# Layer-norm statistics: combining the bn_stats halves with batched vector arithmetic in place of bn_aggr, with matching epsilon and semaphore changes

A Trainium2 kernel in raw Bass, reviewed for correctness before it was run.

## The reference

~~~python
import numpy as np
import jax
import jax.numpy as jnp
def _softmax(x, axis=-1):
    return jax.nn.softmax(x, axis=axis)
def _gelu(x):
    return jax.nn.gelu(x, approximate=True)
def _silu(x):
    return jax.nn.silu(x)
def _sigmoid(x):
    return jax.nn.sigmoid(x)
def _layernorm(x, axis=-1, eps=1e-05):
    m = jnp.mean(x, axis=axis, keepdims=True)
    v = jnp.var(x, axis=axis, keepdims=True)
    return (x - m) / jnp.sqrt(v + eps)
def _scatter_add(tgt, idx, src, axis=0):
    return tgt.at[idx].add(src)
def _segment_sum(src, seg, n):
    return jax.ops.segment_sum(src, seg, n)
kernel_name = 'mk_prb_d1_jaxref_r4_488456'
def setup_inputs(seed: int=0):
    np.random.seed(seed)
    _w = jnp.asarray
    def _L0_attn_setup():
        import jax, jax.numpy as jnp
        import numpy as np
        B, L, D = (4, 1024, 256)
        LN_EPS = 1e-05
        SCAN_EPS = 1e-08
        key = jax.random.key(seed)
        ks = jax.random.split(key, 5)
        s = 1.0 / np.sqrt(D)
        return {'X': jax.random.normal(ks[0], (B, L, D), dtype=jnp.float32), 'Wa': jax.random.normal(ks[1], (D, D), dtype=jnp.float32) * s, 'ba': jnp.zeros((D,), dtype=jnp.float32), 'Wb': jax.random.normal(ks[2], (D, D), dtype=jnp.float32) * s, 'bb': jnp.zeros((D,), dtype=jnp.float32), 'Wc': jax.random.normal(ks[3], (D, D), dtype=jnp.float32) * s, 'bc': jnp.zeros((D,), dtype=jnp.float32), 'gamma': jnp.ones((D,), dtype=jnp.float32), 'beta': jnp.zeros((D,), dtype=jnp.float32), 'h0': jax.random.normal(ks[4], (1, D), dtype=jnp.float32)}
    _L0_attn_in = _L0_attn_setup()
    def _L0_ffn_setup():
        import jax, jax.numpy as jnp
        import numpy as np
        EMB = 256
        FF = 4 * EMB
        def _ternary(w):
            scale = jnp.maximum(jnp.mean(jnp.abs(w)), 1e-08)
            w_t = jnp.clip(jnp.round(w / scale), -1.0, 1.0)
            return w + jax.lax.stop_gradient(w_t - w)
        key = jax.random.key(seed)
        kx, k1, k2, kb1, kb2 = jax.random.split(key, 5)
        x = jax.random.normal(kx, (4, 512, EMB), dtype=jnp.float32)
        lim1 = 1.0 / np.sqrt(EMB)
        lim2 = 1.0 / np.sqrt(FF)
        W1 = jax.random.uniform(k1, (FF, EMB), jnp.float32, -lim1, lim1)
        b1 = jax.random.uniform(kb1, (FF,), jnp.float32, -lim1, lim1)
        W2 = jax.random.uniform(k2, (EMB, FF), jnp.float32, -lim2, lim2)
        b2 = jax.random.uniform(kb2, (EMB,), jnp.float32, -lim2, lim2)
        return {'x': x, 'W1': W1, 'b1': b1, 'W2': W2, 'b2': b2}
    _L0_ffn_in = _L0_ffn_setup()
    _d = {'L0_attn_X': _L0_attn_in['X'], 'L0_attn_Wa': _L0_attn_in['Wa'], 'L0_attn_ba': _L0_attn_in['ba'], 'L0_attn_Wb': _L0_attn_in['Wb'], 'L0_attn_bb': _L0_attn_in['bb'], 'L0_attn_Wc': _L0_attn_in['Wc'], 'L0_attn_bc': _L0_attn_in['bc'], 'L0_attn_gamma': _L0_attn_in['gamma'], 'L0_attn_beta': _L0_attn_in['beta'], 'L0_attn_h0': _L0_attn_in['h0'], 'L0_ffn_W1': _L0_ffn_in['W1'], 'L0_ffn_b1': _L0_ffn_in['b1'], 'L0_ffn_W2': _L0_ffn_in['W2'], 'L0_ffn_b2': _L0_ffn_in['b2']}
    _x0 = _d['L0_attn_X']
    _d['L0_attn_X'] = jax.random.normal(jax.random.fold_in(jax.random.key(seed), 1), (4, 1024, 256), dtype=_x0.dtype)
    del _x0
    return _d
def reference(L0_attn_X, L0_attn_Wa, L0_attn_ba, L0_attn_Wb, L0_attn_bb, L0_attn_Wc, L0_attn_bc, L0_attn_gamma, L0_attn_beta, L0_attn_h0, L0_ffn_W1, L0_ffn_b1, L0_ffn_W2, L0_ffn_b2):
    def _L0_attn_ref(X, Wa, ba, Wb, bb, Wc, bc, gamma, beta, h0):
        import jax, jax.numpy as jnp
        import numpy as np
        B, L, D = (4, 1024, 256)
        LN_EPS = 1e-05
        SCAN_EPS = 1e-08
        mu = jnp.mean(X, axis=-1, keepdims=True)
        var = jnp.mean(jnp.square(X - mu), axis=-1, keepdims=True)
        Z = (X - mu) * jax.lax.rsqrt(var + LN_EPS) * gamma + beta
        A = jax.nn.sigmoid(jnp.einsum('bld,ed->ble', Z, Wa) + ba)
        P = jnp.cumprod(A, axis=1)
        Bx = jnp.einsum('bld,ed->ble', Z, Wb) + bb
        S = jnp.cumsum(Bx / (P + SCAN_EPS), axis=1)
        h = P * (h0[:, None, :] + S)
        C = jnp.einsum('bld,ed->ble', Z, Wc) + bc
        return C * h + X
    def _L0_ffn_ref(x, W1, b1, W2, b2):
        import jax, jax.numpy as jnp
        import numpy as np
        EMB = 256
        FF = 4 * EMB
        def _ternary(w):
            scale = jnp.maximum(jnp.mean(jnp.abs(w)), 1e-08)
            w_t = jnp.clip(jnp.round(w / scale), -1.0, 1.0)
            return w + jax.lax.stop_gradient(w_t - w)
        h = jnp.einsum('bsd,fd->bsf', x, _ternary(W1)) + b1
        h = jax.nn.gelu(h, approximate=False)
        out = jnp.einsum('bsf,df->bsd', h, _ternary(W2)) + b2
        return out
    x = L0_attn_X
    xn = _layernorm(x, axis=-1)
    x = x + _L0_attn_ref(xn, L0_attn_Wa, L0_attn_ba, L0_attn_Wb, L0_attn_bb, L0_attn_Wc, L0_attn_bc, L0_attn_gamma, L0_attn_beta, L0_attn_h0) + _L0_ffn_ref(xn, L0_ffn_W1, L0_ffn_b1, L0_ffn_W2, L0_ffn_b2)
    return x
_drawn_inputs = setup_inputs
def setup_inputs(seed=0):
    import zlib
    import numpy as np
    out = dict(_drawn_inputs(seed))
    spreads = {'L0_attn_ba': (0.0, 0.8),
     'L0_attn_bb': (0.0, 2.0),
     'L0_attn_bc': (0.0, 2.0),
     'L0_attn_gamma': (1.0, 0.6),
     'L0_attn_beta': (0.0, 0.8)}
    factors = {'L0_attn_Wa': 8.0,
     'L0_attn_Wb': 8.0,
     'L0_attn_Wc': 8.0,
     'L0_attn_h0': 39.373,
     'L0_ffn_b1': 24.272,
     'L0_ffn_b2': 64.0}
    for name, (base, spread) in spreads.items():
        noise = np.random.default_rng([zlib.crc32(name.encode()), seed]).standard_normal(out[name].shape)
        drawn = base * np.exp(spread * noise) if base else spread * noise
        out[name] = jnp.asarray(drawn.astype(out[name].dtype))
    for name, factor in factors.items():
        out[name] = (out[name] * factor).astype(out[name].dtype)
    return out
~~~

## The kernel before

This version passed the check below.

~~~python
from contextlib import ExitStack
import concourse.bass as bass
from concourse import mybir
P = 128
ALU = mybir.AluOpType
ACT = mybir.ActivationFunctionType
F32 = mybir.dt.float32
F16 = mybir.dt.float16
LN_EPS = 1e-5
SCAN_EPS = 1e-8
TERNARY_EPS = 1e-8
ROW_SCALE = 2.0**10
WEIGHT_SCALE = 2.0**6
PROJ_SCALE = ROW_SCALE * WEIGHT_SCALE
G_BUFFERS = 4
def build(nc, X, Wa, ba, Wb, bb, Wc, bc, gamma, beta, h0, W1, b1, W2, b2, out):
    TILES, L, D = X.shape
    FF = W1.shape[0]
    SUBS = L // P
    KB = D // P
    FB = FF // P
    HALF = L // 2
    NPROJ = 3 * KB
    BN = 6
    assert L == 1024 and KB == 2 and FB == 8 and TILES >= 3
    PROJ_BIAS, GAMMA, BETA, STATE0, B2 = 0, NPROJ, NPROJ + KB, NPROJ + 2 * KB, NPROJ + 3 * KB
    B1 = NPROJ + 4 * KB
    NPAR = B1 + FB
    x_rows = X.rearrange("b (s p) d -> p b s d", p=P)
    out_rows = out.rearrange("b (s p) d -> p b s d", p=P)
    with ExitStack() as ctx:
        def sb(name, shape, dt=F32):
            return ctx.enter_context(nc.sbuf_tensor(name, shape, dt))
        def sem(name):
            return ctx.enter_context(nc.semaphore(name))
        slot = [ctx.enter_context(nc.psum_tensor(f"slot{i}", [P, L], F32)) for i in range(4)]
        rows = sb("rows", [P, TILES * SUBS * D])
        xn = sb("xn", [P, SUBS, D])
        zn = sb("zn", [P, SUBS, D])
        x_hi = sb("x_hi", [P, KB, L], F16)
        x_lo = sb("x_lo", [P, KB, L], F16)
        z_hi = sb("z_hi", [P, KB, L], F16)
        z_lo = sb("z_lo", [P, KB, L], F16)
        decay = sb("decay", [P, KB, L])
        inverse = sb("inverse", [P, KB, L])
        state = sb("state", [P, KB, L])
        zeros = sb("zeros", [P, L])
        gelu = sb("gelu", [P, G_BUFFERS, L])
        g_hi = sb("g_hi", [P, FB, L], F16)
        g_lo = sb("g_lo", [P, FB, L], F16)
        bn = sb("bn", [P, SUBS, BN])
        moments = sb("moments", [P, SUBS, 2])
        scalars = sb("scalars", [P, 5, SUBS])
        var_eps, rstd, var_n, var_n_eps, rstd_n = (scalars[:, i, :] for i in range(5))
        minus_half = sb("minus_half", [P, SUBS])
        ident = sb("ident", [P, P])
        ident16 = sb("ident16", [P, P], F16)
        averager = sb("averager", [P, P])
        par_rows = sb("par_rows", [NPAR, P])
        par = sb("par", [P, NPAR])
        bias_proj = sb("bias_proj", [P, NPROJ])
        bias_scaled = sb("bias_scaled", [P, NPROJ])
        gamma_scaled = sb("gamma_scaled", [P, KB])
        state0_scaled = sb("state0_scaled", [P, KB])
        w_proj = sb("w_proj", [P, NPROJ, D])
        wT_raw = sb("wT_raw", [P, KB, NPROJ * P])
        wT_scaled = sb("wT_scaled", [P, KB, NPROJ * P])
        w_hi = sb("w_hi", [P, KB, NPROJ * P], F16)
        w_lo = sb("w_lo", [P, KB, NPROJ * P], F16)
        w1_rows = g_hi[:, 0:4, :].rearrange("p a b -> p (a b)").bitcast(F32)
        w2_rows = g_hi[:, 4:8, :].rearrange("p a b -> p (a b)").bitcast(F32)
        w1_tern = g_lo[:, 0:2, :].rearrange("p a b -> p (a b)")
        w2_tern = g_lo[:, 2:4, :].rearrange("p a b -> p (a b)")
        negatives = g_lo[:, 4:8, :].rearrange("p (m a) b -> p m (a b)", m=2)
        magnitudes = gelu[:, 0:2, :].rearrange("p a b -> p (a b)")
        abs_sums = sb("abs_sums", [P, 2])
        threshold = sb("threshold", [P, 2])
        minus_threshold = sb("minus_threshold", [P, 2])
        w1T = sb("w1T", [P, KB, FF], F16)
        w2T = sb("w2T", [P, FB, D], F16)
        x_loaded = sem("x_loaded")
        par_loaded = sem("par_loaded")
        proj_loaded = sem("proj_loaded")
        w1_loaded = sem("w1_loaded")
        w2_loaded = sem("w2_loaded")
        out_stored = sem("out_stored")
        pool_consts = sem("pool_consts")
        ident_started = sem("ident_started")
        ident_made = sem("ident_made")
        ident16_made = sem("ident16_made")
        par_turned = sem("par_turned")
        par_ready = sem("par_ready")
        par_scaled = sem("par_scaled")
        proj_turned = sem("proj_turned")
        proj_scaled = sem("proj_scaled")
        proj_raw = sem("proj_raw")
        proj_hi = sem("proj_hi")
        proj_lo = sem("proj_lo")
        beta_applied = sem("beta_applied")
        bias_summed = sem("bias_summed")
        bias_ready = sem("bias_ready")
        abs_summed = sem("abs_summed")
        mean_abs = sem("mean_abs")
        mean_floored = sem("mean_floored")
        threshold_ready = sem("threshold_ready")
        negatives_ready = sem("negatives_ready")
        ternary_ready = sem("ternary_ready")
        ternary_turned = sem("ternary_turned")
        ternary_placed = sem("ternary_placed")
        bn_done = sem("bn_done")
        moments_done = sem("moments_done")
        scalars_done = sem("scalars_done")
        xn_done = sem("xn_done")
        zn_done = sem("zn_done")
        residual_done = sem("residual_done")
        z_turned = sem("z_turned")
        x_turned = sem("x_turned")
        z_hi_done = sem("z_hi_done")
        z_lo_done = sem("z_lo_done")
        x_hi_done = sem("x_hi_done")
        x_lo_done = sem("x_lo_done")
        gate_summed = sem("gate_summed")
        gate_done = sem("gate_done")
        in_summed = sem("in_summed")
        read_summed = sem("read_summed")
        decay_done = sem("decay_done")
        shifted_done = sem("shifted_done")
        inverse_done = sem("inverse_done")
        term_done = sem("term_done")
        sum_done = sem("sum_done")
        state_done = sem("state_done")
        read_done = sem("read_done")
        up_summed = sem("up_summed")
        gelu_done = sem("gelu_done")
        g_hi_done = sem("g_hi_done")
        g_lo_done = sem("g_lo_done")
        down_summed = sem("down_summed")
        mixed_done = sem("mixed_done")
        out_turned = sem("out_turned")
        out_done = sem("out_done")
        block = ctx.enter_context(nc.Block())
        def tile_rows(t, first, n):
            return rows[:, bass.ds(t * (SUBS * D) + first * D, n * D)]
        @block.sync
        def _(sp):
            for t in range(TILES):
                if t > 0:
                    sp.wait_ge(x_loaded, 16 * t)
                sp.dma_start(tile_rows(t, 0, SUBS).rearrange("p (s d) -> p s d", d=D),
                             x_rows[:, t]).then_inc(x_loaded, 16)
            with sp.Fori(0, TILES) as t:
                for half in range(2):
                    sp.wait_ge(out_done, t * 2 + half + 1)
                    n = SUBS // 2
                    sp.dma_start(out_rows[:, bass.ds(t, 1), half * n:(half + 1) * n, :],
                                 tile_rows(t, half * n, n).rearrange("p (b s d) -> p b s d", b=1, d=D)
                                 ).then_inc(out_stored, 16)
            sp.wait_ge(out_stored, 16 * 2 * TILES)
        @block.gpsimd
        def _(pool):
            nc.gpsimd.memset(ident[:], 0.0).then_inc(ident_started, 1)
            pool.wait_ge(ident_started, 1)
            nc.gpsimd.affine_select(out=ident[:], in_=ident[:], compare_op=ALU.not_equal, fill=1.0,
                                    base=0, pattern=[[-1, P]], channel_multiplier=1).then_inc(ident_made, 1)
            nc.gpsimd.memset(minus_half[:], -0.5).then_inc(pool_consts, 1)
            nc.gpsimd.memset(averager[:], 1.0 / (FF * D)).then_inc(pool_consts, 1)
            nc.gpsimd.memset(zeros[:], 0.0).then_inc(pool_consts, 1)
            def norm_scalars(t):
                n = 6 * t
                var = moments[:, :, 1]
                pool.wait_ge(moments_done, SUBS * t + SUBS)
                nc.gpsimd.tensor_scalar(var_eps, var, LN_EPS, 1.0, ALU.add, ALU.mult).then_inc(scalars_done, 1)
                pool.wait_ge(scalars_done, n + 1)
                nc.gpsimd.tensor_tensor(rstd, var_eps, minus_half[:], ALU.pow).then_inc(scalars_done, 1)
                pool.wait_ge(scalars_done, n + 2)
                nc.gpsimd.tensor_tensor(var_n, var, rstd, ALU.mult).then_inc(scalars_done, 1)
                pool.wait_ge(scalars_done, n + 3)
                nc.gpsimd.tensor_tensor(var_n_eps, var_n, rstd, ALU.mult).then_inc(scalars_done, 1)
                pool.wait_ge(scalars_done, n + 4)
                nc.gpsimd.tensor_scalar(var_n, var_n_eps, LN_EPS, 1.0, ALU.add, ALU.mult).then_inc(scalars_done, 1)
                pool.wait_ge(scalars_done, n + 5)
                nc.gpsimd.tensor_tensor(rstd_n, var_n, minus_half[:], ALU.pow).then_inc(scalars_done, 1)
            def residuals(t):
                for half in range(2):
                    n = SUBS // 2
                    pool.wait_ge(xn_done, SUBS * t + n * (half + 1))
                    r = tile_rows(t, half * n, n)
                    nc.gpsimd.tensor_tensor(r, r, xn[:, half * n:(half + 1) * n, :].rearrange("p s d -> p (s d)"),
                                            ALU.add).then_inc(residual_done, 1)
            def tile(t, last):
                if not last:
                    norm_scalars(t + 1)
                for f in range(FB):
                    pool.wait_ge(g_hi_done, FB * t + f + 1)
                    nc.gpsimd.tensor_tensor(g_lo[:, f, :], gelu[:, f % G_BUFFERS, :], g_hi[:, f, :],
                                            ALU.subtract).then_inc(g_lo_done, 1)
                if not last:
                    residuals(t + 1)
            norm_scalars(0)
            residuals(0)
            tile(0, False)
            with pool.Fori(1, TILES - 1) as t:
                tile(t, False)
            tile(TILES - 1, True)
        @block.scalar
        def _(act):
            for at, v in ((PROJ_BIAS, ba), (PROJ_BIAS + KB, bb), (PROJ_BIAS + 2 * KB, bc), (GAMMA, gamma),
                          (BETA, beta), (STATE0, h0.rearrange("a d -> (a d)")), (B2, b2), (B1, b1)):
                n = v.shape[0] // P
                act.dma_start(par_rows[at:at + n, :], v.rearrange("(k p) -> k p", p=P)).then_inc(par_loaded, 16)
            for i, w in enumerate((Wa, Wb, Wc)):
                act.dma_start(w_proj[:, i * KB:(i + 1) * KB, :],
                              w.rearrange("(k p) d -> p k d", p=P)).then_inc(proj_loaded, 16)
            act.dma_start(w1_rows.rearrange("p (f d) -> p f d", d=D),
                          W1.rearrange("(f p) d -> p f d", p=P)).then_inc(w1_loaded, 16)
            act.dma_start(w2_rows.rearrange("p (k f) -> p k f", f=FF),
                          W2.rearrange("(k p) f -> p k f", p=P)).then_inc(w2_loaded, 16)
            act.wait_ge(ident_made, 1)
            nc.scalar.copy(ident16[:], ident[:]).then_inc(ident16_made, 1)
            def second_norm(t):
                act.wait_ge(scalars_done, 6 * t + 6)
                for s in range(SUBS):
                    act.wait_ge(xn_done, SUBS * t + s + 1)
                    nc.scalar.mul(zn[:, s, :], xn[:, s, :], rstd_n[:, s:s + 1]).then_inc(zn_done, 1)
            def high_part(t, k, turned, hi, done):
                act.wait_ge(turned, KB * t + k + 1)
                nc.scalar.activation(hi[:, k, :], slot[2 + k][:], ACT.Copy, scale=ROW_SCALE).then_inc(done, 1)
            second_norm(0)
            for k in range(KB):
                act.wait_ge(proj_scaled, k + 1)
                nc.scalar.copy(wT_raw[:, k, :], slot[k][:, 0:NPROJ * P]).then_inc(proj_raw, 1)
                nc.scalar.copy(w_hi[:, k, :], wT_scaled[:, k, :]).then_inc(proj_hi, 1)
            for k in range(KB):
                high_part(0, k, z_turned, z_hi, z_hi_done)
            for m, (w, loaded) in enumerate(((w1_rows, w1_loaded), (w2_rows, w2_loaded))):
                act.wait_ge(loaded, 16)
                if m:
                    act.wait_ge(abs_summed, m)
                nc.scalar.activation(magnitudes, w, ACT.Abs, accum_out=abs_sums[:, m:m + 1]).then_inc(abs_summed, 1)
            for k in range(KB):
                high_part(0, k, x_turned, x_hi, x_hi_done)
            def tile(t, last):
                for e in range(KB):
                    act.wait_ge(gate_summed, KB * t + e + 1)
                    nc.scalar.activation(decay[:, e, :], slot[2 + e][:], ACT.Sigmoid, bias=bias_proj[:, e:e + 1],
                                         scale=1.0 / PROJ_SCALE).then_inc(gate_done, 1)
                def g_high(f):
                    act.wait_ge(gelu_done, FB * t + f + 1)
                    nc.scalar.copy(g_hi[:, f, :], gelu[:, f % G_BUFFERS, :]).then_inc(g_hi_done, 1)
                for f in range(FB):
                    act.wait_ge(up_summed, FB * t + f + 1)
                    if f >= G_BUFFERS:
                        act.wait_ge(g_lo_done, FB * t + f - G_BUFFERS + 1)
                    nc.scalar.activation(gelu[:, f % G_BUFFERS, :], slot[(2 + f) % 4][:], ACT.Gelu,
                                         bias=par[:, B1 + f:B1 + f + 1], scale=1.0 / ROW_SCALE).then_inc(gelu_done, 1)
                    if f >= 1:
                        g_high(f - 1)
                g_high(FB - 1)
                if not last:
                    second_norm(t + 1)
                    for k in range(KB):
                        high_part(t + 1, k, z_turned, z_hi, z_hi_done)
                    for k in range(KB):
                        high_part(t + 1, k, x_turned, x_hi, x_hi_done)
            act.wait_ge(bias_ready, 1)
            tile(0, False)
            with act.Fori(1, TILES - 1) as t:
                tile(t, False)
            tile(TILES - 1, True)
        @block.tensor
        def _(pe):
            def turn_norm(t, k, src, produced, turned):
                if produced is not None:
                    pe.wait_ge(produced, SUBS * t + SUBS)
                for s in range(SUBS):
                    mm = nc.tensor.transpose(slot[2 + k][:, s * P:(s + 1) * P], src[:, s, k * P:(k + 1) * P], ident[:])
                mm.then_inc(turned, 1)
            def project(dst, j, summed):
                passes = [(w, z, k) for w, z in ((w_hi, z_hi), (w_hi, z_lo), (w_lo, z_hi)) for k in range(KB)]
                for n, (w, z, k) in enumerate(passes):
                    for half in range(2):
                        c = slice(half * HALF, (half + 1) * HALF)
                        mm = nc.tensor.matmul(dst[:, c], w[:, k, j * P:(j + 1) * P], z[:, k, c],
                                              start=(n == 0), stop=(n == len(passes) - 1))
                mm.then_inc(summed, 1)
            pe.wait_ge(ident_made, 1)
            pe.wait_ge(par_loaded, 16 * 8)
            nc.tensor.transpose(slot[0][:, 0:NPAR], par_rows[:], ident[0:NPAR, 0:NPAR]).then_inc(par_turned, 1)
            pe.wait_ge(proj_loaded, 16 * 3)
            pe.wait_ge(par_ready, 1)
            for k in range(KB):
                for j in range(NPROJ):
                    mm = nc.tensor.transpose(slot[k][:, j * P:(j + 1) * P], w_proj[:, j, k * P:(k + 1) * P], ident[:])
                mm.then_inc(proj_turned, 1)
            for k in range(KB):
                turn_norm(0, k, zn, zn_done, z_turned)
            pe.wait_ge(proj_raw, KB)
            for j in range(NPROJ):
                for k in range(KB):
                    mm = nc.tensor.matmul(slot[0][:, j:j + 1], wT_raw[:, k, j * P:(j + 1) * P],
                                          par[:, BETA + k:BETA + k + 1], start=(k == 0), stop=(k == KB - 1))
            mm.then_inc(beta_applied, 1)
            pe.wait_ge(pool_consts, 2)
            pe.wait_ge(abs_summed, 2)
            nc.tensor.matmul(slot[1][:, 0:2], averager[:], abs_sums[:], start=True, stop=True).then_inc(mean_abs, 1)
            for k in range(KB):
                pe.wait_ge(z_lo_done, k + 1)
                turn_norm(0, k, xn, None, x_turned)
            pe.wait_ge(ident16_made, 1)
            pe.wait_ge(bias_summed, 1)
            pe.wait_ge(ternary_ready, 1)
            w1_out, w2_out = slot[0][:].bitcast(F16), slot[1][:].bitcast(F16)
            for k in range(KB):
                for f in range(FB):
                    mm = nc.tensor.transpose(w1_out[:, k * FF + f * P:k * FF + (f + 1) * P],
                                             w1_tern[:, f * D + k * P:f * D + (k + 1) * P], ident16[:])
            mm.then_inc(ternary_turned, 1)
            pe.wait_ge(ternary_ready, 2)
            for f in range(FB):
                for k in range(KB):
                    mm = nc.tensor.transpose(w2_out[:, f * D + k * P:f * D + (k + 1) * P],
                                             w2_tern[:, k * FF + f * P:k * FF + (f + 1) * P], ident16[:])
            mm.then_inc(ternary_turned, 1)
            pe.wait_ge(proj_lo, KB)
            def turn_out(t, half):
                pe.wait_ge(mixed_done, KB * t + KB)
                for s in range(SUBS // 2):
                    for e in range(KB):
                        tok = (half * (SUBS // 2) + s) * P
                        mm = nc.tensor.transpose(slot[half][:, s * D + e * P:s * D + (e + 1) * P],
                                                 state[:, e, tok:tok + P], ident[:])
                mm.then_inc(out_turned, 1)
            def down(t, k):
                for f in range(FB):
                    pe.wait_ge(g_lo_done, FB * t + f + 1)
                    for g in (g_hi, g_lo):
                        for half in range(2):
                            c = slice(half * HALF, (half + 1) * HALF)
                            mm = nc.tensor.matmul(slot[k][:, c], w2T[:, f, k * P:(k + 1) * P], g[:, f, c],
                                                  start=(f == 0 and g is g_hi), stop=(f == FB - 1 and g is g_lo))
                mm.then_inc(down_summed, 1)
            def tile(t, first, last):
                for e in range(KB):
                    pe.wait_ge(z_lo_done, KB * t + KB)
                    pe.wait_ge(x_lo_done, KB * t + e + 1)
                    project(slot[2 + e], e, gate_summed)
                if not first:
                    for half in range(2):
                        turn_out(t - 1, half)
                else:
                    pe.wait_ge(ternary_placed, 2)
                pe.wait_ge(x_lo_done, KB * t + KB)
                for f in range(FB):
                    if f < 2:
                        pe.wait_ge(gate_done, KB * t + f + 1)
                    elif f < 4:
                        if not first:
                            pe.wait_ge(out_done, 2 * t - 2 + (f - 2) + 1)
                    else:
                        pe.wait_ge(gelu_done, FB * t + f - 4 + 1)
                    dst = slot[(2 + f) % 4]
                    for k in range(KB):
                        for n, xs in enumerate((x_hi, x_lo)):
                            for half in range(2):
                                c = slice(half * HALF, (half + 1) * HALF)
                                mm = nc.tensor.matmul(dst[:, c], w1T[:, k, f * P:(f + 1) * P], xs[:, k, c],
                                                      start=(k == 0 and n == 0), stop=(k == KB - 1 and n == 1))
                    mm.then_inc(up_summed, 1)
                for e in range(KB):
                    pe.wait_ge(gelu_done, FB * t + 5 + 2 * e)
                    project(slot[2 - 2 * e], KB + e, in_summed)
                    pe.wait_ge(gelu_done, FB * t + 6 + 2 * e)
                    project(slot[3 - 2 * e], 2 * KB + e, read_summed)
                if not last:
                    pe.wait_ge(term_done, KB * t + 1)
                    turn_norm(t + 1, 0, zn, zn_done, z_turned)
                    pe.wait_ge(read_done, KB * t + 1)
                    turn_norm(t + 1, 1, zn, zn_done, z_turned)
                pe.wait_ge(term_done, KB * t + 2)
                down(t, 0)
                if not last:
                    for k in range(KB):
                        pe.wait_ge(z_lo_done, KB * t + KB + k + 1)
                        turn_norm(t + 1, k, xn, None, x_turned)
                pe.wait_ge(read_done, KB * t + 2)
                down(t, 1)
            tile(0, True, False)
            with pe.Fori(1, TILES - 1) as t:
                tile(t, False, False)
            tile(TILES - 1, False, True)
            for half in range(2):
                turn_out(TILES - 1, half)
        @block.vector
        def _(dve):
            def statistics(t):
                dve.wait_ge(x_loaded, 16 * t + 16)
                for s in range(SUBS):
                    nc.vector.bn_stats(bn[:, s, :], tile_rows(t, s, 1)).then_inc(bn_done, 1)
                for s in range(SUBS):
                    dve.wait_ge(bn_done, SUBS * t + s + 1)
                    nc.vector.bn_aggr(moments[:, s, :], bn[:, s, :]).then_inc(moments_done, 1)
            def first_norm(t):
                dve.wait_ge(scalars_done, 6 * t + 2)
                for s in range(SUBS):
                    nc.vector.tensor_scalar(xn[:, s, :], tile_rows(t, s, 1), moments[:, s, 0:1], rstd[:, s:s + 1],
                                            ALU.subtract, ALU.mult).then_inc(xn_done, 1)
            def low_part(t, k, hi_done, hi, lo, done):
                dve.wait_ge(hi_done, KB * t + k + 1)
                nc.vector.scalar_tensor_tensor(lo[:, k, :], slot[2 + k][:], ROW_SCALE, hi[:, k, :],
                                               ALU.mult, ALU.subtract).then_inc(done, 1)
            statistics(0)
            dve.wait_ge(par_turned, 1)
            nc.vector.tensor_copy(par[:], slot[0][:, 0:NPAR]).then_inc(par_ready, 1)
            dve.wait_ge(par_ready, 1)
            nc.vector.tensor_scalar(gamma_scaled[:], par[:, GAMMA:GAMMA + KB], WEIGHT_SCALE, None,
                                    ALU.mult).then_inc(par_scaled, 1)
            nc.vector.tensor_scalar(state0_scaled[:], par[:, STATE0:STATE0 + KB], 1.0 / PROJ_SCALE, None,
                                    ALU.mult).then_inc(par_scaled, 1)
            first_norm(0)
            dve.wait_ge(par_scaled, 1)
            for k in range(KB):
                dve.wait_ge(proj_turned, k + 1)
                nc.vector.tensor_scalar(wT_scaled[:, k, :], slot[k][:, 0:NPROJ * P], gamma_scaled[:, k:k + 1], None,
                                        ALU.mult).then_inc(proj_scaled, 1)
            for k in range(KB):
                dve.wait_ge(proj_hi, k + 1)
                nc.vector.tensor_tensor(w_lo[:, k, :], wT_scaled[:, k, :], w_hi[:, k, :],
                                        ALU.subtract).then_inc(proj_lo, 1)
            for k in range(KB):
                low_part(0, k, z_hi_done, z_hi, z_lo, z_lo_done)
            dve.wait_ge(beta_applied, 1)
            nc.vector.tensor_tensor(bias_proj[:], slot[0][:, 0:NPROJ], par[:, PROJ_BIAS:PROJ_BIAS + NPROJ],
                                    ALU.add).then_inc(bias_summed, 1)
            dve.wait_ge(bias_summed, 1)
            nc.vector.tensor_scalar(bias_scaled[:], bias_proj[:], PROJ_SCALE, None, ALU.mult).then_inc(bias_ready, 1)
            dve.wait_ge(mean_abs, 1)
            nc.vector.tensor_scalar(threshold[:], slot[1][:, 0:2], TERNARY_EPS, 0.5,
                                    ALU.max, ALU.mult).then_inc(mean_floored, 1)
            dve.wait_ge(mean_floored, 1)
            nc.vector.tensor_scalar(minus_threshold[:], threshold[:], -1.0, None, ALU.mult).then_inc(threshold_ready, 1)
            dve.wait_ge(threshold_ready, 1)
            for m, (w, tern) in enumerate(((w1_rows, w1_tern), (w2_rows, w2_tern))):
                nc.vector.tensor_scalar(negatives[:, m, :], w, minus_threshold[:, m:m + 1], None,
                                        ALU.is_lt).then_inc(negatives_ready, 1)
                dve.wait_ge(negatives_ready, m + 1)
                nc.vector.scalar_tensor_tensor(tern, w, threshold[:, m:m + 1], negatives[:, m, :],
                                               ALU.is_gt, ALU.subtract).then_inc(ternary_ready, 1)
            for k in range(KB):
                low_part(0, k, x_hi_done, x_hi, x_lo, x_lo_done)
            for m, dst in enumerate((w1T, w2T)):
                dve.wait_ge(ternary_turned, m + 1)
                nc.vector.tensor_copy(dst[:].rearrange("p a b -> p (a b)"), slot[m][:].bitcast(F16)
                                      ).then_inc(ternary_placed, 1)
            dve.wait_ge(pool_consts, 3)
            def finish_rows(t, half):
                dve.wait_ge(out_turned, 2 * t + half + 1)
                n = SUBS // 2
                r = tile_rows(t, half * n, n)
                nc.vector.tensor_tensor(r, slot[half][:], r, ALU.add).then_inc(out_done, 1)
            def tile(t, first, last):
                if not first:
                    for half in range(2):
                        finish_rows(t - 1, half)
                if not last:
                    statistics(t + 1)
                n = KB * t
                for e in range(KB):
                    dve.wait_ge(gate_done, n + e + 1)
                    nc.vector.tensor_tensor_scan(decay[:, e, :], decay[:, e, :], zeros[:], 1.0,
                                                 ALU.mult, ALU.add).then_inc(decay_done, 1)
                for e in range(KB):
                    dve.wait_ge(decay_done, n + e + 1)
                    nc.vector.tensor_scalar(inverse[:, e, :], decay[:, e, :], SCAN_EPS, PROJ_SCALE * PROJ_SCALE,
                                            ALU.add, ALU.mult).then_inc(shifted_done, 1)
                for e in range(KB):
                    dve.wait_ge(shifted_done, n + e + 1)
                    nc.vector.reciprocal(inverse[:, e, :], inverse[:, e, :]).then_inc(inverse_done, 1)
                if not last:
                    dve.wait_ge(residual_done, 2 * t + 2)
                    first_norm(t + 1)
                for e in range(KB):
                    dve.wait_ge(inverse_done, n + e + 1)
                    dve.wait_ge(in_summed, n + e + 1)
                    nc.vector.scalar_tensor_tensor(state[:, e, :], slot[2 - 2 * e][:],
                                                   bias_scaled[:, KB + e:KB + e + 1], inverse[:, e, :],
                                                   ALU.add, ALU.mult).then_inc(term_done, 1)
                    dve.wait_ge(term_done, n + e + 1)
                    nc.vector.tensor_tensor_scan(state[:, e, :], state[:, e, :], zeros[:], 0.0,
                                                 ALU.add, ALU.add).then_inc(sum_done, 1)
                    dve.wait_ge(sum_done, n + e + 1)
                    nc.vector.scalar_tensor_tensor(state[:, e, :], state[:, e, :], state0_scaled[:, e:e + 1],
                                                   decay[:, e, :], ALU.add, ALU.mult).then_inc(state_done, 1)
                    dve.wait_ge(state_done, n + e + 1)
                    dve.wait_ge(read_summed, n + e + 1)
                    nc.vector.scalar_tensor_tensor(state[:, e, :], slot[3 - 2 * e][:],
                                                   bias_scaled[:, 2 * KB + e:2 * KB + e + 1], state[:, e, :],
                                                   ALU.add, ALU.mult).then_inc(read_done, 1)
                if not last:
                    for k in range(KB):
                        low_part(t + 1, k, z_hi_done, z_hi, z_lo, z_lo_done)
                def mix(e):
                    dve.wait_ge(read_done, n + e + 1)
                    dve.wait_ge(down_summed, n + e + 1)
                    nc.vector.scalar_tensor_tensor(state[:, e, :], slot[e][:], par[:, B2 + e:B2 + e + 1],
                                                   state[:, e, :], ALU.add, ALU.add).then_inc(mixed_done, 1)
                mix(0)
                if not last:
                    for k in range(KB):
                        low_part(t + 1, k, x_hi_done, x_hi, x_lo, x_lo_done)
                mix(1)
            tile(0, True, False)
            with dve.Fori(1, TILES - 1) as t:
                tile(t, False, False)
            tile(TILES - 1, False, True)
            for half in range(2):
                finish_rows(TILES - 1, half)
_INS = ["L0_attn_X", "L0_attn_Wa", "L0_attn_ba", "L0_attn_Wb", "L0_attn_bb", "L0_attn_Wc", "L0_attn_bc",
        "L0_attn_gamma", "L0_attn_beta", "L0_attn_h0", "L0_ffn_W1", "L0_ffn_b1", "L0_ffn_W2", "L0_ffn_b2"]
def kernel(**inputs):
    import numpy as _np
    import concourse.bacc as _bacc
    from concourse import mybir as _mybir
    from concourse.bass_utils import run_bass_kernel_spmd as _run
    nc = _bacc.Bacc("TRN2", target_bir_lowering=False, num_devices=1)
    arrays, args = {}, []
    for name in _INS:
        a = _np.ascontiguousarray(inputs[name])
        arrays[f"in_{name}_dram"] = a
        args.append(nc.dram_tensor(f"in_{name}_dram", a.shape, _mybir.dt.from_np(a.dtype), kind="ExternalInput").ap())
    shape = inputs["L0_attn_X"].shape
    args.append(nc.dram_tensor("out_dram", shape, _mybir.dt.float32, kind="ExternalOutput").ap())
    build(nc, *args)
    r = _run(nc, [arrays], core_ids=[0])
    return r.results[0]["out_dram"]
~~~

## The change

The change replaces eight small `bn_aggr` instructions per tile with six vector instructions that work on all eight row groups at once. They combine the even and odd halves left by `bn_stats` into a mean and a variance, held in separate `mean` and `var` tensors. On the Pool engine the two epsilon additions become `tensor_tensor` adds against a constant column `eps_column`. Semaphore counts for the Pool constants and the moments are renumbered to match.

~~~diff
--- before.py
+++ after.py
@@ -48,9 +48,13 @@
         gelu = sb("gelu", [P, G_BUFFERS, L])
         g_hi = sb("g_hi", [P, FB, L], F16)
         g_lo = sb("g_lo", [P, FB, L], F16)
         bn = sb("bn", [P, SUBS, BN])
-        moments = sb("moments", [P, SUBS, 2])
+        halves = sb("halves", [P, 4, SUBS])
+        mean_sum, mean_gap, square_sum, gap_square = (halves[:, i, :] for i in range(4))
+        mean = sb("mean", [P, SUBS])
+        var = sb("var", [P, SUBS])
+        eps_column = sb("eps_column", [P, SUBS])
         scalars = sb("scalars", [P, 5, SUBS])
         var_eps, rstd, var_n, var_n_eps, rstd_n = (scalars[:, i, :] for i in range(5))
         minus_half = sb("minus_half", [P, SUBS])
         ident = sb("ident", [P, P])
@@ -107,8 +111,9 @@
         ternary_ready = sem("ternary_ready")
         ternary_turned = sem("ternary_turned")
         ternary_placed = sem("ternary_placed")
         bn_done = sem("bn_done")
+        halves_done = sem("halves_done")
         moments_done = sem("moments_done")
         scalars_done = sem("scalars_done")
         xn_done = sem("xn_done")
         zn_done = sem("zn_done")
@@ -162,23 +167,23 @@
             pool.wait_ge(ident_started, 1)
             nc.gpsimd.affine_select(out=ident[:], in_=ident[:], compare_op=ALU.not_equal, fill=1.0,
                                     base=0, pattern=[[-1, P]], channel_multiplier=1).then_inc(ident_made, 1)
             nc.gpsimd.memset(minus_half[:], -0.5).then_inc(pool_consts, 1)
+            nc.gpsimd.memset(eps_column[:], LN_EPS).then_inc(pool_consts, 1)
             nc.gpsimd.memset(averager[:], 1.0 / (FF * D)).then_inc(pool_consts, 1)
             nc.gpsimd.memset(zeros[:], 0.0).then_inc(pool_consts, 1)
             def norm_scalars(t):
                 n = 6 * t
-                var = moments[:, :, 1]
-                pool.wait_ge(moments_done, SUBS * t + SUBS)
-                nc.gpsimd.tensor_scalar(var_eps, var, LN_EPS, 1.0, ALU.add, ALU.mult).then_inc(scalars_done, 1)
+                pool.wait_ge(moments_done, 2 * t + 2)
+                nc.gpsimd.tensor_tensor(var_eps, var[:], eps_column[:], ALU.add).then_inc(scalars_done, 1)
                 pool.wait_ge(scalars_done, n + 1)
                 nc.gpsimd.tensor_tensor(rstd, var_eps, minus_half[:], ALU.pow).then_inc(scalars_done, 1)
                 pool.wait_ge(scalars_done, n + 2)
-                nc.gpsimd.tensor_tensor(var_n, var, rstd, ALU.mult).then_inc(scalars_done, 1)
+                nc.gpsimd.tensor_tensor(var_n, var[:], rstd, ALU.mult).then_inc(scalars_done, 1)
                 pool.wait_ge(scalars_done, n + 3)
                 nc.gpsimd.tensor_tensor(var_n_eps, var_n, rstd, ALU.mult).then_inc(scalars_done, 1)
                 pool.wait_ge(scalars_done, n + 4)
-                nc.gpsimd.tensor_scalar(var_n, var_n_eps, LN_EPS, 1.0, ALU.add, ALU.mult).then_inc(scalars_done, 1)
+                nc.gpsimd.tensor_tensor(var_n, var_n_eps, eps_column[:], ALU.add).then_inc(scalars_done, 1)
                 pool.wait_ge(scalars_done, n + 5)
                 nc.gpsimd.tensor_tensor(rstd_n, var_n, minus_half[:], ALU.pow).then_inc(scalars_done, 1)
             def residuals(t):
                 for half in range(2):
@@ -195,8 +200,9 @@
                     nc.gpsimd.tensor_tensor(g_lo[:, f, :], gelu[:, f % G_BUFFERS, :], g_hi[:, f, :],
                                             ALU.subtract).then_inc(g_lo_done, 1)
                 if not last:
                     residuals(t + 1)
+            pool.wait_ge(pool_consts, 2)
             norm_scalars(0)
             residuals(0)
             tile(0, False)
             with pool.Fori(1, TILES - 1) as t:
@@ -299,9 +305,9 @@
                 for k in range(KB):
                     mm = nc.tensor.matmul(slot[0][:, j:j + 1], wT_raw[:, k, j * P:(j + 1) * P],
                                           par[:, BETA + k:BETA + k + 1], start=(k == 0), stop=(k == KB - 1))
             mm.then_inc(beta_applied, 1)
-            pe.wait_ge(pool_consts, 2)
+            pe.wait_ge(pool_consts, 3)
             pe.wait_ge(abs_summed, 2)
             nc.tensor.matmul(slot[1][:, 0:2], averager[:], abs_sums[:], start=True, stop=True).then_inc(mean_abs, 1)
             for k in range(KB):
                 pe.wait_ge(z_lo_done, k + 1)
@@ -395,15 +401,25 @@
             def statistics(t):
                 dve.wait_ge(x_loaded, 16 * t + 16)
                 for s in range(SUBS):
                     nc.vector.bn_stats(bn[:, s, :], tile_rows(t, s, 1)).then_inc(bn_done, 1)
-                for s in range(SUBS):
-                    dve.wait_ge(bn_done, SUBS * t + s + 1)
-                    nc.vector.bn_aggr(moments[:, s, :], bn[:, s, :]).then_inc(moments_done, 1)
+                n = 4 * t
+                dve.wait_ge(bn_done, SUBS * t + SUBS)
+                nc.vector.tensor_tensor(mean_gap, bn[:, :, 1], bn[:, :, 4], ALU.subtract).then_inc(halves_done, 1)
+                nc.vector.tensor_tensor(mean_sum, bn[:, :, 1], bn[:, :, 4], ALU.add).then_inc(halves_done, 1)
+                nc.vector.tensor_tensor(square_sum, bn[:, :, 2], bn[:, :, 5], ALU.add).then_inc(halves_done, 1)
+                dve.wait_ge(halves_done, n + 1)
+                nc.vector.scalar_tensor_tensor(gap_square, mean_gap, 0.25, mean_gap,
+                                               ALU.mult, ALU.mult).then_inc(halves_done, 1)
+                dve.wait_ge(halves_done, n + 2)
+                nc.vector.tensor_scalar(mean[:], mean_sum, 0.5, None, ALU.mult).then_inc(moments_done, 1)
+                dve.wait_ge(halves_done, n + 4)
+                nc.vector.scalar_tensor_tensor(var[:], square_sum, 1.0 / D, gap_square,
+                                               ALU.mult, ALU.add).then_inc(moments_done, 1)
             def first_norm(t):
                 dve.wait_ge(scalars_done, 6 * t + 2)
                 for s in range(SUBS):
-                    nc.vector.tensor_scalar(xn[:, s, :], tile_rows(t, s, 1), moments[:, s, 0:1], rstd[:, s:s + 1],
+                    nc.vector.tensor_scalar(xn[:, s, :], tile_rows(t, s, 1), mean[:, s:s + 1], rstd[:, s:s + 1],
                                             ALU.subtract, ALU.mult).then_inc(xn_done, 1)
             def low_part(t, k, hi_done, hi, lo, done):
                 dve.wait_ge(hi_done, KB * t + k + 1)
                 nc.vector.scalar_tensor_tensor(lo[:, k, :], slot[2 + k][:], ROW_SCALE, hi[:, k, :],
@@ -450,9 +466,9 @@
             for m, dst in enumerate((w1T, w2T)):
                 dve.wait_ge(ternary_turned, m + 1)
                 nc.vector.tensor_copy(dst[:].rearrange("p a b -> p (a b)"), slot[m][:].bitcast(F16)
                                       ).then_inc(ternary_placed, 1)
-            dve.wait_ge(pool_consts, 3)
+            dve.wait_ge(pool_consts, 4)
             def finish_rows(t, half):
                 dve.wait_ge(out_turned, 2 * t + half + 1)
                 n = SUBS // 2
                 r = tile_rows(t, half * n, n)
~~~

## The check

The check is the build for the chip, then a run in the instruction-level simulator with its race detector on. The run must end, and the outputs must be finite and agree with the reference within bounds. The ways it can end:

A. it passes
B. a data race: two accesses to the same memory (SBUF, PSUM or DRAM) that nothing orders, a PSUM bank conflict among them
C. a semaphore race: a wait that different increments can meet, or an increment or clear that is not ordered with a wait and can change what the wait sees
D. deadlock or hang: instructions wait on each other for ever, whether the build finds the cycle, the simulator stops, or the run times out
E. NaN or inf turns up in an output or on the way
F. wrong values: finite, but they differ from the reference by more than the check allows
G. a read of memory that was never written or still holds another tile's data, or an access out of bounds
H. the build refuses the kernel: no space, an operand or instruction that the hardware rules do not allow, or a check of the builder such as low-precision accumulation
I. the chip stops the program with an error

## The review, before the run

**Statistics chain on the Vector engine.** The Trainium skill's page "VectorE: DVE Perf Modes" says that program order alone does not make a same-engine read-after-write safe, so every link needs a wait.
- The reads of `bn` follow `dve.wait_ge(bn_done, SUBS * t + SUBS)`. Eight `bn_stats` per tile give exactly that count.
- `halves_done` rises four times per tile: gap n+1, sum n+2, squares n+3, gap square n+4, with `n = 4 * t`.
- `gap_square` reads `mean_gap` after n+1, and `mean` reads `mean_sum` after n+2. `var` reads `square_sum` and `gap_square` after n+4.
- All increments come from one in-order engine. The earlier passing version relied on the same kind of intermediate wait for `bn_done`.

**`moments_done`.** It now rises by two per tile, and Pool waits for `2 * t + 2`. Tile 0 gives 2 and tile 3 gives 8. The calls are `statistics(0)`, then `statistics(t + 1)` for t = 0..2, so every wait is met. No old `SUBS * t + SUBS` wait on it remains.

**`mean` into `first_norm`.** There is no direct wait, but the chain holds. The `mean` write raises `moments_done`, Pool waits for both increments, Pool raises `scalars_done`, and `first_norm` waits for `6 * t + 2`. The old `moments` used the same path.

**Reuse across tiles.**
- `bn` is overwritten by the next `bn_stats` only after the Vector engine has waited for n+4, which covers all three readers of `bn`.
- `mean_sum`, `square_sum` and `gap_square` are last read by instructions that raise `moments_done`. That returns to the Vector engine through Pool and `scalars_done`.
- `var` is read by Pool as late as its third scalar step. `second_norm` waits for `6 * t + 6`. From there `zn_done`, `z_turned` and `z_hi_done` lead to `low_part(t, ...)`, which precedes `statistics(t + 1)`. The overwrite is therefore ordered.
- `rstd` and `rstd_n` are rewritten after the next tile's `moments_done`, which follows their readers as before.

**Pool constants.** The order is `minus_half` (1), `eps_column` (2), `averager` (3), `zeros` (4). The tensor engine's wait for `averager` moved from 2 to 3, and the Vector engine's wait for `zeros` from 3 to 4. These are the only other waits on `pool_consts`. The first Pool step now reads `eps_column` directly, and `pool.wait_ge(pool_consts, 2)` covers both columns. The skill's "GPSIMD Engine Reference" explains why a wait is prudent between Pool instructions.

**Deadlock.** Pool's `norm_scalars(t + 1)` waits on `statistics(t + 1)`, issued early in the Vector engine's `tile(t)`. That point depends only on the load and earlier work, as before.

**Shapes and names.** `bn[:, :, 1]` and its siblings are `[P, 8]` with a step of six fp32. The `halves` slices, `mean`, `var` and `eps_column` are also `[P, 8]`. All operands start at partition 0. `mean[:, s:s + 1]` is a valid pointer scalar. Nothing refers to `moments` any longer, and the local `var` that would have shadowed the tensor is gone.

**Space.** The large tensors come to roughly 175 KiB per partition. The new ones add under 300 bytes and `moments` is removed. One more semaphore is added.

**Numerics.** For two halves of 128, the mean is half the sum of means. The variance is (M2e + M2o)/256 + (gap/2)². With evens at 1 and odds at 3, the gap is -2 and `gap_square` is 1, the correct variance. With zero gap and each half at variance 1, the sum is 256/256 = 1. `scalar_tensor_tensor` applies the scalar to the first input and then the second tensor, as `low_part` already uses it. Both variance terms are non-negative, so `pow` with -0.5 stays finite. Differences from `bn_aggr` are at rounding level.

**Least trusted place.** The algebra assumes that fields 1 and 4 of `bn_stats` are half means, and that fields 2 and 5 are variance times count over equal halves. If fields 2 and 5 held plain variances, `1.0 / D` would make that term 128 times too small. No code shown proves the layout, but six values as two (count, mean, count × variance) triples fit `BN = 6` and an aggregating `bn_aggr`.

Chances: A 89%, B 2%, C 1%, D 1%, E 0.5%, F 5%, G 0.5%, H 1%, I 0%.

Forecast: A

## The result

The version passed the check.

## An earlier try

An earlier version of this change failed with a data race:

~~~text
RaceCondition: Single-core race (core 0)
READ(eps_column) without proper synchronization with prior op WRITE(eps_column) which is Pool instruction #9, but this READ is only synchronized with Pool instructions through #5.
Prior Instruction I-105 :  PL Memset out=[dt.float32@eps_column_set:[[8, 128], [1, 8]]] mode=Const constant=925353388  update:S[pool_consts]++1
Current Instruction I-109 :  PL TensorTensor wait:S[moments_done]>=2 out=[dt.float32@scalars_set:[[40, 128], [1, 8]]] in=[dt.float32@var_set:[[8, 128], [1, 8]], dt.float32@eps_column_set:[[8, 128], [1, 8]]] op=AluOpType.add  update:S[scalars_done]++1
~~~

From that version to this one:

~~~diff
--- before.py
+++ after.py
@@ -201,6 +201,7 @@
                                             ALU.subtract).then_inc(g_lo_done, 1)
                 if not last:
                     residuals(t + 1)
+            pool.wait_ge(pool_consts, 2)
             norm_scalars(0)
             residuals(0)
             tile(0, False)
~~~

## Why

**The first Pool read of `eps_column`.** This place is decided by a run. In the earlier try, `norm_scalars(0)` started with `pool.wait_ge(moments_done, 2 * t + 2)` and then read `eps_column`. That wait is fed by the Vector engine and says nothing about the Pool memset. The detector reported "READ(eps_column) without proper synchronization with prior op WRITE(eps_column)". The memset it names carries constant 925353388, the fp32 bits of 1e-5. The only change from that try to this version is `pool.wait_ge(pool_consts, 2)`.

The count is right. `minus_half` raises `pool_consts` to 1 and `eps_column` raises it to 2, both from one queue. A wait for 1 would cover only `minus_half` (not run).

The kernel before needed no such wait. Its first scalar step used the immediate `LN_EPS`. `minus_half` was first read one step later, after `pool.wait_ge(scalars_done, n + 1)`, which waits on a Pool instruction issued after the memset. The new first step moved a constant read ahead of every such wait.

**Renumbered constants.** The increments are `minus_half` 1, `eps_column` 2, `averager` 3, `zeros` 4. The tensor engine now waits for 3 before it uses `averager`, and the Vector engine for 4 before `zeros`. Left at 2 and 3, each wait would have stopped one memset short (not run).

**The Vector chain.** `halves_done` rises by four per tile in issue order: gap, sum, squares, gap square. With `n = 4 * t`, `gap_square` waits for n+1, `mean` for n+2 and `var` for n+4. The fourth increment is `gap_square` itself, so n+4 also covers the three readers of `bn` and the reader of `mean_gap` before the next tile overwrites them.

**`moments_done`.** It rises by two per tile over four tiles, and the waits are 2, 4, 6 and 8. Keeping the old `SUBS * t + SUBS` would have asked for 8 when only 2 had been posted, and Pool would have stopped at tile 0 (not run).

**Overwriting `var` and `mean`.** Pool reads `var` last in its third step, while `first_norm` waits only for `6 * t + 2`. The longer path closes it. `second_norm` waits for `6 * t + 6`, then `zn_done`, `z_turned` and `z_hi_done` lead to `low_part(t, ...)` on the Vector engine, ahead of `statistics(t + 1)`. The same path starts from `xn_done`, so it also puts the `first_norm` reads of `mean` before its next write.

**Numbers.** For two halves of 128 the variance is (M2a + M2b)/256 + gap²/4, which is what `1.0 / D` and `0.25` compute. If fields 2 and 5 were plain variances, that term would be 128 times too small. `xn` would then be roughly ten times too large in a typical row, and it enters the output directly as a residual. The pass makes that reading untenable.

**What is not settled.** The gap term is weakly tested. For unit normal rows, gap² averages 2/128, so the term is about 0.004 of a variance near 1. The bounds are not shown, so the factor `0.25` rests on the algebra more than on the run. No timing is shown, so nothing says whether the change is faster.

## On a chip

The pass leaves open whether the chip's `bn_stats` writes the same six fields as the simulator; nothing shown settles that. The added Pool wait is safe either way: the Trainium skill's page "GPSIMD Engine Reference" warns of stale reads where a different core wrote the partitions, and here the memset and the add cover the same partitions. Whether the chip would also have been right without the wait was not run.

## The review in hindsight

The forecast of A was right. The deciding step was the Pool constants paragraph: "The first Pool step now reads `eps_column` directly, and `pool.wait_ge(pool_consts, 2)` covers both columns." That is the line whose absence made the earlier try fail.

The step was argued too weakly. The review calls a wait "prudent" and leans on the GPSIMD page. That page's warning is about partitions written by a different core. Here both instructions cover all 128 partitions from partition 0, so each core reads its own data. The wait was required because nothing else tied the memset to the read: `moments_done` comes from the Vector engine. Comparing this with `minus_half`, first read after a `scalars_done` wait, would have shown that the wait was indispensable.

The reuse list also leaves out the overwrite of `mean` after `first_norm` reads it. That is safe through `xn_done` and the path the review traced for `var`.

The doubt about the layout of `bn_stats` was fairly marked as unproved by the code, and the pass answered it for the simulator.

## What to carry to other kernels

When an immediate becomes a constant tensor, find the first read of that tensor and name the wait that holds it until the write has completed, even when writer and reader share an engine. A wait on another engine's semaphore does not order them unless that increment is itself ordered after the write, as the race on `eps_column` showed. When an increment is inserted into a counted sequence, recount every later wait on that semaphore. When one aggregate instruction is split into several, check that a wait covers each link, since the vector engine's program order does not make a read after a write safe.
